# A change to a kernel

A Trainium2 kernel in raw Bass. Each change is traced through the code before it is run; then its result is given, and at the end why.

## The inputs

The reference program's inputs, by name, type and shape:

~~~text
x: float32 [32, 64, 128]
ctx_1024: float32 [32, 1601, 128]
L0_xattn_qkv_w: float32 [384, 128]
L0_xattn_qkv_b: float32 [384]
L0_xattn_sa_out_w: float32 [128, 128]
L0_xattn_sa_out_b: float32 [128]
L0_xattn_in_proj_w: float32 [384, 128]
L0_xattn_in_proj_b: float32 [384]
L0_xattn_mha_out_w: float32 [128, 128]
L0_xattn_mha_out_b: float32 [128]
L0_xattn_lin1_w: float32 [512, 128]
L0_xattn_lin1_b: float32 [512]
L0_xattn_lin2_w: float32 [128, 512]
L0_xattn_lin2_b: float32 [128]
L0_xattn_ln1_g: float32 [128]
L0_xattn_ln1_b: float32 [128]
L0_xattn_ln2_g: float32 [128]
L0_xattn_ln2_b: float32 [128]
L0_xattn_ln3_g: float32 [128]
L0_xattn_ln3_b: float32 [128]
L0_attn_wq: float32 [128, 128]
L0_attn_w_down: float32 [128, 64]
L0_attn_wk_up: float32 [64, 128]
L0_attn_wv_up: float32 [64, 128]
L0_attn_wo: float32 [128, 128]
L0_ffn_gate_weight: float32 [32, 128]
L0_ffn_e_score_correction_bias: float32 [32]
L0_ffn_experts_gate_up: float32 [32, 128, 128]
L0_ffn_experts_down: float32 [32, 128, 64]
L0_ffn_shared_gate_w: float32 [128, 128]
L0_ffn_shared_up_w: float32 [128, 128]
L0_ffn_shared_down_w: float32 [128, 128]
L1_xattn_W_Q: float32 [128, 128]
L1_xattn_b_Q: float32 [128]
L1_xattn_W_K: float32 [128, 128]
L1_xattn_b_K: float32 [128]
L1_xattn_W_V: float32 [128, 128]
L1_xattn_b_V: float32 [128]
L1_xattn_W_O: float32 [128, 128]
L1_xattn_b_O: float32 [128]
L1_attn_Wq: float32 [128, 128]
L1_attn_bq: float32 [128]
L1_attn_Wk: float32 [128, 128]
L1_attn_bk: float32 [128]
L1_attn_Wv: float32 [128, 128]
L1_attn_bv: float32 [128]
L1_attn_Wo: float32 [128, 128]
L1_attn_bo: float32 [128]
L1_attn_Ws1: float32 [128, 64]
L1_attn_bs1: float32 [64]
L1_attn_Ws2: float32 [64, 1]
L1_attn_bs2: float32 [1]
L1_ffn_W_in: float32 [2040, 128]
L1_ffn_b_in: float32 [2040]
L1_ffn_W_out: float32 [128, 2040]
~~~

## The kernel

This version passes the check below. Parts that the changes do not touch are left out, as marked.

~~~python
from contextlib import ExitStack
import numpy as np
import concourse.bass as bass
from concourse import mybir
ALU = mybir.AluOpType
ACT = mybir.ActivationFunctionType
AX = mybir.AxisListType
F32 = mybir.dt.float32
BF16 = mybir.dt.bfloat16
B, S, D, NK = 32, 64, 128, 1601
N = B * S
CH = 512
NC = N // CH
# ... lines 14 to 18 left out
TREES, NODES, INNER, LEAVES = 8, 255, 127, 128
FF = 512
SEL_K = 16
RAW = 96
ROWS = 98
HALF = 50
PAD = 9
TILE = 128
KTILES = [(t * TILE, min(TILE, NK - t * TILE)) for t in range(-(-NK // TILE))]
BIG = 3e38
SLOTS = 4
# ... lines 30 to 37 stand in the diff
        self.d = D // heads
        self.hg = heads // 4
        self.W = heads * S
# ... lines 41 to 45 left out
        col = 0
# ... lines 47 to 56 left out
        self.rows = self.pair * (self.d + 1)
        self.tiles = KTILES if cross else [(0, S)]
        per_exp = 1024 // self.W
# ... lines 60 to 79 stand in the diff
    def number_jobs(self):
        self.job_at, self.filled, self.freed, self.owner = {}, {}, {}, []
        count = {"act": 0, "dve": 0}
# ... lines 83 to 91 left out
        for b, kind, n in ((0, "K", 4), (0, "V", 4), (1, "K", 4), (0, "M", len(self.mjobs)), (0, "R", 1)):
            for j in range(n):
                number(b, kind, j)
        for b in range(B):
            for kind, j in self.order:
                if kind in AHEAD:
# ... lines 98 to 106 stand in the diff
    def emptied_before(self, job):
        need = {}
        for at in self.job_at[job]:
            if at >= self.work_banks:
# ... lines 111 to 114 left out
XA0 = Attention("xa0", 8, True)
SA0 = Attention("sa0", 16, False, masked=True, values_k=64)
XA1 = Attention("xa1", 16, True)
# ... lines 118 to 131 left out
W_COLS = _o
# ... lines 133 to 143 left out
def kernel_body(nc, xT, ctxT, wpack, bpack, experts, picks, trees, outT):
    ROUTED = nc.dram_tensor("routed", (E, N), F32, kind="Internal").ap()
    ctx = ExitStack()
    with ctx:
        def sb(name, shape, dt):
            return ctx.enter_context(nc.sbuf_tensor(name, shape, dt))
        sems = {}
        def sem(name):
            if name not in sems:
                sems[name] = ctx.enter_context(nc.semaphore(name))
            return sems[name]
        ps = ctx.enter_context(nc.psum_tensor("ps", [128, 8, 512], F32))
        W = sb("W", [128, W_COLS], F32)
        WB = sb("WB", [128, B_COLS], BF16)
        X = sb("X", [128, N], F32)
        T = sb("T", [128, N], F32)
        ABO = sb("ABO", [128, 8192], F32)
        A = ABO[:, 0:N]
        Bt = ABO[:, N:2 * N]
        C = sb("C", [128, N], F32)
        QS = sb("QS", [128, 4, N], BF16)
# ... lines 165 to 170 stand in the diff
        QW = sb("QW", [128, 8, 8 * S], BF16)
        HM = sb("HM", [128, 2], BF16)
        Pb = sb("Pb", [128, 4, 1024], F32)
        VS = sb("VS", [128, 2, 8 * 3 * PAD], F32)
        OE = sb("OE", [128, 2, 4 * S], F32)
        BV = sb("BV", [128, 4], F32)
        MX = sb("MX", [128, 2, 32], F32)
        MG = sb("MG", [128, 2, 8], F32)
        MH = sb("MH", [128, 2, 16, 2], BF16)
# ... lines 180 to 185 left out
        def w(name, a=0, b=None, rows=128):
            o, n = W_AT[name]
            return W[0:rows, o + a:o + (n if b is None else b)]
        def wb(name, rows=128):
            o, n = B_AT[name]
            return WB[0:rows, o:o + n]
        def bias(name, rows=128):
# ... lines 193 to 210 left out
        def layernorm(role, eng, call, src, dst, ready, gain=None, shift=None, banks_ready=None):
# ... lines 212 to 279 left out
            if role == "dve":
# ... lines 281 to 286 left out
                dve_reciprocal(2)
                dve_scale(0)
                dve_reciprocal(3)
# ... lines 290 to 308 stand in the diff
                        row, c0 = 64 * h, 32 * g + 16 * h
                        if kind == "q":
                            pair = parts[c0:c0 + 16, 0:1, :].broadcast_to([16, 2, N])
                        else:
                            pair = parts[c0:c0 + 16, :, :]
                        eng.dma_start(stacked[row:row + 32, g, :], pair).then_inc(stacked_s, 16)
                        eng.dma_start(stacked[row + 34:row + 50, g, :], parts[c0:c0 + 16, order[2], :]).then_inc(stacked_s, 16)
            return stacked_s, (call + 1) * 16 * 16
        def project_split(role, eng, call, weights, bname, ready, parts, bank=lo_bank):
            pe_s, hi_s, lo_s = sem("proj_sum"), sem("proj_hi"), sem("proj_lo")
            n = call * NC
            for c in range(NC):
# ... lines 321 to 323 left out
                if role == "act":
                    eng.wait_ge(pe_s, n + c + 1)
                    nc.scalar.activation(ck(parts[:, 0, :], c), bank(c), ACT.Identity,
                                         bias=bias(bname)).then_inc(hi_s, 1)
                if role == "dve":
                    eng.wait_ge(hi_s, n + c + 1)
# ... lines 330 to 335 stand in the diff
        def cross_attention(role, eng, att, part, bname, inputs_ready=None, banks_ready=None):
# ... lines 337 to 343 stand in the diff
            scores, exps, pv, oev, own = (sem(f"cross_{k}") for k in ("scores", "exps", "pv", "oev", "own"))
# ... lines 345 to 364 stand in the diff
            def banks_free(job):
                for by, count in att.emptied_before(job).items():
                    eng.wait_ge(freed[by], XA0.total[by] * past + count)
# ... lines 368 to 371 left out
            def unit(b, x):
                return b * NE + x
            def score_banks(b, x):
                first, last = sorted((2 * unit(b, x) + i) % att.score_banks for i in range(2))
                return ps[:, first:last + 1:last - first, :]
            def buffer(b, x):
                return unit(b, x) % 4
            def pe_keys(b, j):
# ... lines 380 to 445 stand in the diff
                    eng.wait_ge(*emptied((b, "V", 3), "act"))
                    if b:
                        eng.wait_ge(oev, items + b)
                    else:
                        eng.wait_ge(vones, 2 * past + 2)
                eng.wait_ge(exps, units + unit(b, x) + 1)
                for ti, tile in enumerate(att.exps[x]):
                    _, n = att.tiles[tile]
                    for r, quad, h0, nh, v0, oc in att.groups:
# ... lines 455 to 461 stand in the diff
            def pe_value_bias():
                for r, quad, h0, nh, v0, oc in att.groups:
                    m = nh * (att.d + 1)
                    mm = nc.tensor.matmul(ps[32 * quad:32 * quad + m, SUM, r:r + 1], w(f"{t}_vb", v0, v0 + m),
                                          w("mean", 0, 1), start=True, stop=True, skip_group_check=True,
                                          tile_position=(0, 32 * quad))
                mm.then_inc(bv_rows, 1)
            def pe_value_bias_out():
                eng.wait_ge(bv_cols, past + 1)
                for r in range(2):
                    mm = nc.tensor.matmul(ps[:, SUM, 8:9], w(f"{t}_o", r * D, (r + 1) * D), BV[:, r:r + 1],
                                          start=(r == 0), stop=(r == 1))
# ... lines 474 to 490 stand in the diff
            def act_values(b, j):
                job = (b, "V", j)
                if j == 0 and b >= 2:
                    eng.wait_ge(pv, units + (b - 1) * NE)
# ... lines 495 to 497 left out
                nc.scalar.activation(
                    V[0:n, b % 2, ts[0]:ts[0] + len(ts), 0:att.NV].rearrange("p t (h e) -> p t h e", h=att.H)[:, :, :, 0:att.d],
                    work(job)[0:n, 0:len(ts) * D].rearrange("p (t h e) -> p t h e", t=len(ts), h=att.H),
                    ACT.Copy).then_inc(freed["act"], 1)
            def act_output(b):
                eng.wait_ge(pv, units + (b + 1) * NE)
                if att.pair == 1:
                    nc.scalar.activation(Oall[:, b, :], ps[:, SUM, 0:att.NO], ACT.Copy).then_inc(oev, 1)
                else:
                    if b >= 2:
                        eng.wait_ge(own, 3 * (b - 1))
                    nc.scalar.activation(OE[:, b % 2, :], ps[:, SUM, 0:2 * att.NO], ACT.Copy).then_inc(oev, 1)
            def pool_own(b):
# ... lines 511 to 515 left out
                eng.wait_ge(oev, items + b + 1)
                nc.gpsimd.tensor_tensor(out, both[:, :, 0, :], mine[0], ALU.mult).then_inc(own, 1)
# ... lines 518 to 528 stand in the diff
                eng.wait_ge(*emptied(job, "act"))
                nc.vector.scalar_tensor_tensor(keys(b)[:, 1, c0:c0 + n], work(job)[:, 0:n], bias(f"bk{t[-1]}"),
                                               keys(b)[:, 0, c0:c0 + n], ALU.add, ALU.subtract).then_inc(freed["dve"], 1)
            def dve_maxima(b, j):
                job = (b, "M", j)
                g, c0, n = att.mjobs[j]
                eng.wait_ge(*filled_with(job))
                if j == 0 and b >= 2:
                    eng.wait_ge(negm, items + b - 1)
                first, last = att.banks(job)[0], att.banks(job)[-1]
# ... lines 539 to 556 stand in the diff
                nc.vector.scalar_tensor_tensor(MH[:, b % 2, 0:att.units, 0], top, -2.0, top, ALU.mult, ALU.add).then_inc(mx, 1)
                eng.wait_ge(mx, 2 * items + 2 * b + 2)
                nc.vector.scalar_tensor_tensor(MH[:, b % 2, 0:att.units, 1], top, -1.0, MH[:, b % 2, 0:att.units, 0],
                                               ALU.mult, ALU.subtract).then_inc(negm, 1)
# ... lines 561 to 578 stand in the diff
                else:
                    eng.wait_ge(*filled_with((b - 3, "V", len(att.vjobs) - 1)))
                eng.dma_start(context(b), ctxT[b]).then_inc(s_ctx[b % 3], 16)
            def sp_stack(b):
# ... lines 583 to 599 stand in the diff
                        pe_keys(0, j)
                    if role == "act":
                        act_keys(0, j)
                    if role == "dve":
                        dve_keys_low(0, j)
                if role == "sp":
# ... lines 606 to 612 stand in the diff
                    pe_values(0, j)
                pe_value_bias_out()
# ... lines 615 to 656 left out
            if role == "dve":
                eng.wait_ge(*banks_ready)
                nc.vector.memset(ps[:, SUM, :], 0.0).then_inc(ready, 1)
                eng.wait_ge(bv_rows, past + 1)
                nc.vector.tensor_copy(BV[:, 0:2], ps[:, SUM, 0:2]).then_inc(bv_cols, 1)
                eng.wait_ge(bv_out, past + 1)
                nc.vector.tensor_tensor(BV[:, 2:3], ps[:, SUM, 8:9], bias(bname), ALU.add)
                for j in range(4):
                    dve_keys_low(1, j)
# ... lines 666 to 697 stand in the diff
                if att.pair == 2:
                    pool_own(B - 1)
            if role == "sp":
# ... lines 701 to 709 left out
        def self_attention(role, eng, att, q_stacked, k_stacked, src, banks_ready):
            pairs, kk, rows = B // 2, att.values_k, HALF + 1
            past = 1 if att is SA1 else 0
            Oall = ABO[:, 0:B * att.NO].rearrange("p (b o) -> p b o", b=B)
            filled, mx, negm, qbuilt = (sem(f"self_{k}") for k in ("filled", "mx", "negm", "qbuilt"))
            scores, exps, pv, oev, ready = (sem(f"self_{k}") for k in ("scores", "exps", "pv", "oev", "ready"))
            freed = {"act": sem("self_freed_act"), "dve": sem("self_freed_dve")}
            before = pairs * past
            mask_rows = (sem("mask_rows"), 16 * (4 + 16 * past))
            half = [slice(64 * h, 64 * h + rows) for h in range(2)]
# ... lines 720 to 733 left out
            def work(job):
                return ps[:, 4 + (filled_at[job] - 1) % 4, :]
# ... lines 736 to 744 left out
            def queries(p, u):
                return QW[:, p % 4 * 2 + u, :]
# ... lines 747 to 750 left out
                nc.tensor.matmul(work(("V", p, 0))[:, 0:att.NV], src[0:kk, 2 * p * S:(2 * p + 2) * S],
                                 w(f"{att.name}_v", rows=kk), start=True, stop=True).then_inc(filled, 1)
            def pe_maxima(p):
# ... lines 754 to 756 left out
                for u in range(2):
                    for g in range(4):
                        for h in range(2):
                            mm = nc.tensor.matmul(work(("M", p, h))[:, (u * 4 + g) * S:(u * 4 + g + 1) * S],
                                                  queries(p, u)[half[h], g * 128:(g + 1) * 128],
                                                  KSA[half[h], g, tokens(p, u)], start=True, stop=True,
                                                  tile_position=(64 * h, 0))
                mm.then_inc(filled, 2)
            def pe_shift_rows(p):
                eng.wait_ge(negm, before + p + 1)
                for u in range(2):
                    bank_free(("R", p, u))
                    for g in range(4):
                        for h in range(2):
                            row = 32 + 64 * h
                            mm = nc.tensor.matmul(work(("R", p, u))[row:row + 2, g * 128:(g + 1) * 128],
                                                  MH[:, p % 2, h * 8 + u * 4 + g, :], wb("ident16"),
                                                  start=True, stop=True, tile_position=(0, row))
# ... lines 775 to 789 left out
            def pe_product(p):
# ... lines 791 to 796 left out
                for r, i, quad, head, v0, oc in att.products():
                    for u in range(2):
                        mm = nc.tensor.matmul(
# ... lines 800 to 803 left out
                            tile_position=(64 * u, 32 * quad))
# ... lines 805 to 836 left out
            def dve_shift(p):
# ... lines 838 to 841 left out
                top = MX[:, p % 2, 0:16]
# ... lines 843 to 846 left out
            def dve_shift_rows(p):
                eng.wait_ge(*filled_with(("R", p, 1)))
                nc.vector.tensor_copy(queries(p, 1)[96:98, :], work(("R", p, 1))[96:98, :]).then_inc(freed["dve"], 1)
            def pool_queries(p):
                if p >= 4:
                    eng.wait_ge(scores, before + p - 3)
                for u in range(2):
                    if before + p + u:
                        eng.wait_ge(qbuilt, 2 * before + 2 * p + u)
                    nc.gpsimd.tensor_tensor(
                        queries(p, u)[0:64 + rows, :].rearrange("p (g h q) -> p g h q", g=4, h=2),
                        QS[0:64 + rows, :, tokens(p, u)].unsqueeze(2).broadcast_to([64 + rows, 4, 2, S]),
                        HM[0:64 + rows, :].unsqueeze(1).unsqueeze(3).broadcast_to([64 + rows, 4, 2, S]), ALU.mult
                        ).then_inc(qbuilt, 1)
            if role == "pe":
# ... lines 862 to 868 stand in the diff
                pe_maxima(1)
                pe_shift_rows(0)
# ... lines 871 to 919 left out
        def attention_out(role, eng, att, call, wname, den, bname, dst, residual):
# ... lines 921 to 937 left out
            def part(c):
# ... lines 939 to 1230 left out
            def unit(sweep, item, cc):
                return (item + sweep * NI) * 2 + cc
# ... lines 1233 to 1560 left out
        def program(role, eng):
            first_w, stream, rest_w = sem("loaded_first"), sem("loaded_stream"), sem("loaded_rest")
            if role == "sp":
                eng.dma_start(W[:, 0:W_EARLY], wpack[:, 0:W_EARLY]).then_inc(first_w, 16)
                load_context(role, eng, XA0, 0)
                eng.dma_start(X[:, :], xT).then_inc(stream, 16)
                eng.dma_start(W[:, W_EARLY:], wpack[:, W_EARLY:]).then_inc(rest_w, 16)
                eng.dma_start(WB[:, :], bpack).then_inc(rest_w, 16)
                load_context(role, eng, XA0, 1)
            if role == "dve":
                nc.vector.memset(epst[:, :], EPS).then_inc(sem("eps_set"), 1)
                nc.vector.memset(HM[:, :], 0.0).then_inc(sem("half_zero"), 1)
# ... lines 1573 to 1580 stand in the diff
            keys_out = cross_attention(role, eng, XA0, "first", "bo0")
            if role == "pe":
                eng.wait_ge(stream, 16)
            s = layernorm(role, eng, 0, X, T, None, banks_ready=keys_out)
# ... lines 1585 to 1592 stand in the diff
            s = dense_ff(role, eng, s)
            s = layernorm(role, eng, 3, A, T, s, gain="g3", shift="b3")
            s = add_to_stream(role, eng, s)
            if role == "sp":
                eng.wait_ge(sem("cross_scores"), B * XA0.NE)
                for stacked, line in ((KSA, "krow"), (QS, "qrow")):
                    for row in (HALF, 64 + HALF):
                        eng.dma_start(stacked[row:row + 1, :, :].rearrange("a g (b q) -> a (g b) q", b=B),
                                      wb(line, rows=1).unsqueeze(1).broadcast_to([1, 4 * B, S])).then_inc(sem("mask_rows"), 16)
                eng.wait_ge(sem("half_zero"), 1)
                (hm2, _), (hm4, _) = B_AT["hm2"], B_AT["hm4"]
                for row in (0, 64):
# ... lines 1605 to 1614 stand in the diff
                for c in range(NC):
                    eng.wait_ge(s[0], s[1] + c)
                    nc.tensor.matmul(lo_bank(c)[0:64, :], w("down"), ck(T, c), start=True, stop=True).then_inc(lat_pe, 1)
            if role == "act":
                for c in range(NC):
# ... lines 1620 to 1626 stand in the diff
            s = attention_out(role, eng, SA0, 1, "sa0_o", "den16", None, X, X)
            s = layernorm(role, eng, 5, X, T, s)
            s = moe_stage(role, eng, s)
            if role == "pe":
                eng.wait_ge(s[0], NC)
            if role == "sp":
# ... lines 1633 to 1648 stand in the diff
            mask_dmas(role, eng, "act", [(1, HALF), (1, 64 + HALF), (0, 64 + HALF)])
            k_stacked = split_halves(role, eng, 1, k_lo, KSA, "k", (0, 1))
            self_attention(role, eng, SA1, q_stacked, k_stacked, T, (k_lo[0], k_lo[1] + NC - 1))
            s = attention_out(role, eng, SA1, 3, "sa1_o", "den16", "s_bo", X, X)
# ... lines 1653 to 1678 left out
    for r, quad, h0, nh, v0, oc in att.groups:
# ... lines 1680 to 1688 left out
    for r, quad, h0, nh, v0, oc in att.groups:
# ... lines 1690 to 1696 left out
    for r, quad, h0, nh, v0, oc in att.groups:
# ... lines 1698 to 1723 left out
    wp = np.zeros((128, W_COLS), z)
# ... lines 1725 to 1779 left out
    for r, quad, h0, nh, v0, oc in SA0.groups:
# ... lines 1781 to 1839 left out
    rows = np.arange(RAW) % 32
    for hg, dd in ((2, 16), (4, 8)):
        heads = (rows[:, None] // dd == np.arange(hg)[None, :]).astype(z)
# ... lines 1843 to 1852 left out
        args.append(nc.dram_tensor(name, a.shape, mybir.dt.from_np(a.dtype), kind="ExternalInput").ap())
# ... lines 1854 to 1857 left out
~~~

## The check

Each version is built for the chip and then run in the instruction-level simulator with its race detector on. The run must end, and the outputs must be finite and agree with the reference within bounds. A version can fail by a data race, a semaphore race, a deadlock, NaN or inf, wrong values, a read of memory that it has not written, or a refusal by the build. The simulator fills memory that was never written with NaN and refuses most reads of bytes that still belong to an earlier tile. The race detector takes semaphore waits and drains, with what follows from them, as order. Queue order serves between TensorE's matmuls and transposes, except in the row-tile case below; on another engine it does not order a compute instruction's write after an earlier compute instruction's read, whatever the distance. It also counts as data races, when nothing orders them, two engines on one PSUM bank and 32-partition quadrant, reads included; two matmuls from different row tiles of one tiling mode into one bank and quadrant; and two Pool instructions in which different Q7 cores both read or both write the same 16 partitions, the cores being counted from each operand's start partition. A wait on an engine's compute instruction covers its earlier compute instructions. Most reads of SBUF or PSUM bytes last written under another tensor's name are refused, padding included.

## Change 1, to the kernel above

~~~diff
--- before.py
+++ after.py
@@ -30,8 +30,7 @@
 ORDERS = {
     16: ("M0 K0 K1 H0 H1 P-1 S0 M1 K2 K3 S1 H2 H3 V0 M2 S2 V1 M3 S3 M4 P0 M5 S4 P1 M6 S5 M7 P2 M8 S6 M9 P3 P4 S7 "
          "M10 P5 M11 S8 M12 P6 P7 M13 S9 V2 M14 S10 M15 P8 P9 S11 V3 P10 R0 P11 S12 "),
-    8: ("P-1 M0 M1 K0 K1 K2 H0 K3 V0 H1 H2 H3 M2 S0 M3 V1 M4 S1 M5 S2 M6 M7 M8 P0 P1 M9 S3 M10 M11 S4 M12 V2 M13 "
-         "S5 M14 S6 V3 M15 P2 P3 P4 R0 P5 ")}
+    8: ("M0 K0 H0 K1 P-1 H1 S0 M1 K2 H2 K3 S1 V0 V1 H3 M2 S2 P0 M3 P1 M4 S3 V2 M5 S4 M6 P2 M7 S5 V3 P3 P4 P5 R0 S6 ")}
 class Attention:
     def __init__(self, name, heads, cross, masked=False, values_k=D):
         self.name, self.H, self.cross, self.masked, self.values_k = name, heads, cross, masked, values_k
@@ -60,20 +59,22 @@
         self.exps = [list(range(i, min(i + per_exp, len(self.tiles)))) for i in range(0, len(self.tiles), per_exp)]
         self.NE = len(self.exps)
         self.units = heads // 2
-        self.halved = heads == 16
+        self.single = cross and heads == 8
         q4 = 402
         self.kchunks = [(c * q4, min(q4, NK - c * q4)) for c in range(4)] if cross else []
         self.vjobs = [list(range(i, min(i + 4, len(self.tiles)))) for i in range(0, len(self.tiles), 4)]
-        self.mjobs = [(u, c0, n) for u in range(4) for c0, n in self.kchunks]
+        self.mjobs = [(u, c0, n) for u in range(2 if self.single else 4) for c0, n in self.kchunks]
         self.scale = 1.0 / float(np.sqrt(self.d))
         if cross:
-            self.score_banks, self.sum_bank, self.work_banks = (3, 3, 4) if self.halved else (4, 4, 3)
-            self.stacks = 16 if self.halved else 12
+            self.score_banks, self.sum_bank, self.work_banks = 3, 3, 4
+            self.stacks = 8
             self.order = [(t[0], int(t[1:])) for t in ORDERS[heads].split()]
             self.number_jobs()
             self.late = sum(1 for kind, j in self.order if kind == "P" and j < 0)
     def columns(self, head):
-        return (head // 2 % 2 * 8 + head // 4 * 2 + head % 2) * S if self.halved else head * S
+        return (head // 2 % 2 * 8 + head // 4 * 2 + head % 2) * S
+    def probabilities(self, head, ti):
+        return head % 2 * 512 + ti * 256 + head // 2 * S if self.single else self.columns(head)
     def products(self):
         return [(r, i, quad, h0 + i, v0 + i * (self.d + 1) + h0 // 2 * PAD, r * S)
                 for r in range(2) for i in range(self.pair) for gr, quad, h0, nh, v0, oc in self.groups if gr == r]
@@ -98,9 +99,9 @@
                     number(b + AHEAD[kind], kind, j)
         self.total = dict(count)
     def banks_of(self, job):
-        return 2 if job[1] == "M" and self.halved else 1
+        return 2 if job[1] == "M" else 1
     def emptied_by(self, job):
-        return {"K": ["act", "dve"], "V": ["act"], "M": ["dve"], "R": ["act", "dve"] if self.halved else ["act"]}[job[1]]
+        return {"K": ["act", "dve"], "V": ["act"], "M": ["dve"], "R": ["act", "dve"]}[job[1]]
     def banks(self, job):
         first = 8 - self.work_banks
         return sorted(first + at % self.work_banks for at in self.job_at[job])
@@ -165,6 +166,8 @@
         HL = sb("HL", [128, 2, N], BF16)
         HLQ = ABO[:, 2 * N:3 * N].bitcast(BF16).rearrange("p (a n) -> p a n", a=2)
         CT = sb("CT", [128, 2, NK], F32)
+        CL = sb("CL", [128, NK], BF16)
+        WS = sb("WS", [128, 2, 2, D], BF16)
         KST = sb("KST", [128, 3, 4, NK], BF16)
         KSA = KST[:, :, :, :].rearrange("p a g k -> p (a g k)")[:, 0:4 * N].rearrange("p (g n) -> p g n", g=4)
         V = sb("V", [128, 2, len(KTILES), 144], F32)
@@ -290,19 +293,11 @@
                 for c in range(1, NC):
                     dve_scale(c)
             return out_s, n + 1
-        def split_rows(role, eng, call, done, stacked, kind, by_act):
-            stacked_s = sem(f"stacked_{kind}")
-            if role in ("sp", "act"):
-                eng.wait_ge(done[0], done[1] + NC - 1)
-                for g in by_act if role == "act" else [g for g in range(4) if g not in by_act]:
-                    for p, part in enumerate((0, 0, 1)):
-                        eng.dma_start(stacked[32 * p:32 * p + 32, g, :],
-                                      HLQ[32 * g:32 * g + 32, part, :]).then_inc(stacked_s, 16)
-            return stacked_s, (call + 1) * 12 * 16
         def split_halves(role, eng, call, done, stacked, kind, by_act=()):
             stacked_s = sem(f"halves_{kind}")
             parts, order = (HLQ, (0, 0, 1)) if kind == "q" else (HL, (0, 1, 0))
             if role == "sp" or role == "act" and by_act:
+                eng.wait_ge(sem("ones_set"), 4)
                 eng.wait_ge(done[0], done[1] + NC - 1)
                 for g in by_act if role == "act" else [g for g in range(4) if g not in by_act]:
                     for h in range(2):
@@ -330,6 +325,18 @@
                     nc.vector.scalar_tensor_tensor(ck(parts[:, 1, :], c), bank(c), bias(bname), ck(parts[:, 0, :], c),
                                                    ALU.add, ALU.subtract).then_inc(lo_s, 1)
             return lo_s, n + 1
+        def split_weights(role, eng, att, call):
+            hi_s, lo_s = sem("weights_hi"), sem("weights_lo")
+            if role == "pool":
+                eng.wait_ge(sem("ones_set"), 4)
+            values = w(f"{att.name}_v").rearrange("p (h e) -> p h e", e=att.d + 1)[:, :, 0:att.d]
+            for k, full in enumerate((w(f"{att.name}_k").rearrange("p (h e) -> p h e", e=att.d), values)):
+                hi, lo = [WS[:, k, part, :].rearrange("p (h e) -> p h e", e=att.d) for part in range(2)]
+                if role == "act":
+                    nc.scalar.activation(hi, full, ACT.Copy).then_inc(hi_s, 1)
+                if role == "pool":
+                    eng.wait_ge(hi_s, 2 * call + k + 1)
+                    nc.gpsimd.tensor_tensor(lo, full, hi, ALU.subtract).then_inc(lo_s, 1)
         def load_context(role, eng, att, item):
             if role == "sp":
                 eng.dma_start(CT[:, item, :], ctxT[item]).then_inc(sem(f"cross_ctx{item}"), 16)
@@ -337,7 +344,7 @@
             t, NE = att.name, att.NE
             Oall = (ABO[:, N:N + B * att.NO] if att.H == 8 else ABO[:, 0:B * att.NO]).rearrange("p (b o) -> p b o", b=B)
             s_ctx = [sem(f"cross_ctx{i}") for i in range(3)]
-            s_kst = [sem(f"{t}_kst{i}") for i in range(3)]
+            s_kst = [[sem(f"{t}_kst{i}_groups{p}") for p in range(2)] for i in range(3)]
             freed = {"act": sem("cross_freed_act"), "dve": sem("cross_freed_dve")}
             filled = sem(f"{t}_filled")
             mx, negm, qbuilt = (sem(f"cross_{k}") for k in ("mx", "negm", "qbuilt"))
@@ -345,20 +352,27 @@
             ready, vones, bv_rows, bv_cols, bv_out = (sem(f"cross_{k}") for k in ("ready", "vones", "bvr", "bvc", "bvo"))
             past = 1 if att is XA1 else 0
             items = B * past
+            shifts = slice(32, 34), slice(96, 98)
             units = B * XA0.NE * past
             spare = T if past else A
             SUM = att.sum_bank
             half = [slice(64 * h, 64 * h + HALF) for h in range(2)]
-            def heads(x):
-                return x.rearrange("p (h e) -> p h e", e=att.d + 1)[:, :, 0:att.d]
             def keys(b):
                 return C[:, :].bitcast(BF16).rearrange("p (a n) -> p a n", a=2) if b % 2 else HL
             def context(b):
                 return CT[:, b % 3, :] if b % 3 < 2 else spare[:, 0:NK]
+            def context_hi(b):
+                return context(b).bitcast(BF16).rearrange("p (n t) -> p n t", t=2)[:, :, 1]
+            def context_lo(b):
+                if b % 3 == 2:
+                    return CL[:, :]
+                return ABO[:, 3 * N:4 * N].bitcast(BF16)[:, b % 3 * N:b % 3 * N + NK]
+            def lowered(b):
+                return sem("cross_low"), items + b + 1
             def context_in(b):
                 return s_ctx[b % 3], 16 * (len(range(b % 3, B, 3)) * past + b // 3 + 1)
-            def kst_landed(b):
-                return s_kst[b % 3], (b // 3 + 1) * att.stacks * 16
+            def kst_landed(b, p):
+                return s_kst[b % 3][p], (b // 3 + 1) * att.stacks * 16
             def work(job):
                 banks = att.banks(job)
                 return ps[:, banks[0], :] if len(banks) == 1 else ps[:, banks[0]:banks[1] + 1:banks[1] - banks[0], :]
@@ -380,66 +394,78 @@
                 job = (b, "K", j)
                 c0, n = att.kchunks[j]
                 if j == 0:
-                    eng.wait_ge(*context_in(b))
+                    eng.wait_ge(*(lowered(b) if b else context_in(b)))
                 banks_free(job)
-                nc.tensor.matmul(work(job)[:, 0:n], w(f"{t}_k"), context(b)[:, c0:c0 + n],
-                                 start=True, stop=True).then_inc(filled, 1)
+                if b:
+                    for i, (wp, moving) in enumerate(((0, context_hi(b)), (1, context_hi(b)), (0, context_lo(b)))):
+                        mm = nc.tensor.matmul(work(job)[:, 0:n], WS[:, 0, wp, :], moving[:, c0:c0 + n],
+                                              start=(i == 0), stop=(i == 2))
+                else:
+                    mm = nc.tensor.matmul(work(job)[:, 0:n], w(f"{t}_k"), context(b)[:, c0:c0 + n], start=True, stop=True)
+                mm.then_inc(filled, 1)
             def pe_values(b, j):
                 job = (b, "V", j)
+                if b == 0 and j == 0:
+                    eng.wait_ge(sem("weights_lo"), 2 * past + 2)
+                    eng.wait_ge(*lowered(0))
                 banks_free(job)
                 for i, tile in enumerate(att.vjobs[j]):
                     k0, n = att.tiles[tile]
-                    mm = nc.tensor.matmul(heads_out(work(job)[0:n, i * D:(i + 1) * D]), context(b)[:, k0:k0 + n],
-                                          heads(w(f"{t}_v")), start=True, stop=True)
+                    for k, (still, wp) in enumerate(((context_hi(b), 0), (context_hi(b), 1), (context_lo(b), 0))):
+                        mm = nc.tensor.matmul(work(job)[0:n, i * D:(i + 1) * D], still[:, k0:k0 + n],
+                                              WS[:, 1, wp, :], start=(k == 0), stop=(k == 2))
                 mm.then_inc(filled, 1)
-            def heads_out(x):
-                return x.rearrange("p (h e) -> p h e", e=att.d)
+            def queries(b, h, g):
+                return QS[half[h], g, b * S:(b + 1) * S]
             def pe_maxima(b, j):
                 job = (b, "M", j)
-                g, c0, n = att.mjobs[j]
-                if j == 0:
-                    eng.wait_ge(qbuilt, items + b + 1)
-                    eng.wait_ge(*kst_landed(b))
+                u, c0, n = att.mjobs[j]
+                if j == 0 and not att.single:
+                    eng.wait_ge(qbuilt, b + 1)
+                if j in (0, len(att.mjobs) // 2):
+                    eng.wait_ge(*kst_landed(b, 2 * j // len(att.mjobs)))
                 banks_free(job)
-                if att.halved:
-                    for h in range(2):
-                        mm = nc.tensor.matmul(work(job)[:, h, 0:n], QW[half[h], b % 3, g * 128:(g + 1) * 128],
-                                              KST[half[h], b % 3, g, c0:c0 + n], start=True, stop=True,
+                for h in range(2):
+                    if att.single:
+                        for i in range(2):
+                            g = 2 * u + i
+                            mm = nc.tensor.matmul(work(job)[64 * i:64 * i + 64, h, 0:n], queries(b, h, g),
+                                                  KST[half[h], b % 3, g, c0:c0 + n], start=True, stop=True,
+                                                  skip_group_check=True, tile_position=(64 * h, 64 * i))
+                    else:
+                        mm = nc.tensor.matmul(work(job)[:, h, 0:n], QW[half[h], b % 3, u * 128:(u + 1) * 128],
+                                              KST[half[h], b % 3, u, c0:c0 + n], start=True, stop=True,
                                               tile_position=(64 * h, 0))
-                else:
-                    mm = nc.tensor.matmul(work(job)[:, 0:n], QW[0:RAW, b % 3, g * 128:(g + 1) * 128],
-                                          KST[0:RAW, b % 3, g, c0:c0 + n], start=True, stop=True)
                 mm.then_inc(filled, 1)
             def pe_shift_rows(b, j):
                 job = (b, "R", j)
                 if j == 0:
                     eng.wait_ge(negm, items + b + 1)
                 banks_free(job)
-                for g in range(4):
-                    for h in range(2) if att.halved else (None,):
-                        unit_at, row = (g, 96) if h is None else (2 * g + h, 32 + 64 * h)
-                        mm = nc.tensor.matmul(work(job)[row:row + 2, g * 128:(g + 1) * 128], MH[:, b % 2, unit_at, :],
+                for u in range(att.units // 2):
+                    for h in range(2):
+                        row = 32 + 64 * h
+                        mm = nc.tensor.matmul(work(job)[row:row + 2, u * 128:(u + 1) * 128], MH[:, b % 2, 2 * u + h, :],
                                               wb("ident16"), start=True, stop=True, tile_position=(0, row))
                 mm.then_inc(filled, 1)
             def pe_scores(b, x):
                 if x == 0:
                     for by in att.freed[(b, "R", 0)]:
                         eng.wait_ge(*emptied((b, "R", 0), by))
-                emptied_exp = unit(b, x) - (1 if att.score_banks == 3 else 2)
+                emptied_exp = unit(b, x) - 1
                 if emptied_exp >= 0:
                     eng.wait_ge(exps, units + emptied_exp + 1)
                 out = score_banks(b, x)
                 for ti, tile in enumerate(att.exps[x]):
                     k0, n = att.tiles[tile]
                     for g in range(4):
-                        if att.halved:
-                            for h in range(2):
-                                mm = nc.tensor.matmul(out[0:n, h, g * 128:(g + 1) * 128], KST[half[h], b % 3, g, k0:k0 + n],
-                                                      QW[half[h], b % 3, g * 128:(g + 1) * 128], start=True, stop=True,
-                                                      tile_position=(64 * h, 0))
-                        else:
-                            mm = nc.tensor.matmul(out[0:n, ti, g * 128:(g + 1) * 128], KST[0:ROWS, b % 3, g, k0:k0 + n],
-                                                  QW[0:ROWS, b % 3, g * 128:(g + 1) * 128], start=True, stop=True)
+                        for h in range(2):
+                            if att.single:
+                                col, wide, moving = ti * 256 + g * S, S, queries(b, h, g)
+                            else:
+                                col, wide, moving = g * 128, 128, QW[half[h], b % 3, g * 128:(g + 1) * 128]
+                            mm = nc.tensor.matmul(out[0:n, h, col:col + wide], KST[half[h], b % 3, g, k0:k0 + n], moving,
+                                                  start=True, stop=True, tile_position=(64 * h, 0))
                 mm.then_inc(scores, 1)
             def pe_product(b, x):
                 if x == 0:
@@ -455,7 +481,7 @@
                         m = nh * (att.d + 1)
                         mm = nc.tensor.matmul(
                             ps[32 * quad:32 * quad + m, SUM, oc:oc + nh * S], V[0:n, b % 2, tile, v0:v0 + m],
-                            Pb[0:n, buffer(b, x), ti * att.W + att.columns(h0):ti * att.W + att.columns(h0) + nh * S],
+                            Pb[0:n, buffer(b, x), att.probabilities(h0, ti):att.probabilities(h0, ti) + nh * S],
                             start=(tile == 0 and r == 0), stop=(tile == len(att.tiles) - 1),
                             skip_group_check=True, tile_position=(0, 32 * quad))
                 mm.then_inc(pv, 1)
@@ -474,17 +500,18 @@
                 mm.then_inc(bv_out, 1)
             def act_exp(b, x):
                 n = att.tiles[att.exps[x][0]][1]
-                banks = len(att.exps[x]) * att.W // 512
+                wide = len(att.exps[x]) * att.W // 2
                 if unit(b, x) >= 4:
                     eng.wait_ge(pv, units + unit(b, x) - 3)
                 eng.wait_ge(scores, units + unit(b, x) + 1)
-                nc.scalar.activation(Pb[0:n, buffer(b, x), 0:banks * 512].rearrange("p (a c) -> p a c", a=banks),
-                                     score_banks(b, x)[0:n, 0:banks, :], ACT.Exp, scale=att.scale).then_inc(exps, 1)
+                nc.scalar.activation(Pb[0:n, buffer(b, x), :].rearrange("p (a c) -> p a c", a=2)[:, :, 0:wide],
+                                     score_banks(b, x)[0:n, :, 0:wide], ACT.Exp, scale=att.scale).then_inc(exps, 1)
             def act_keys(b, j):
                 job = (b, "K", j)
                 c0, n = att.kchunks[j]
                 if j == 0 and b >= 2:
-                    eng.wait_ge(*kst_landed(b - 2))
+                    for p in range(2):
+                        eng.wait_ge(*kst_landed(b - 2, p))
                 eng.wait_ge(*filled_with(job))
                 nc.scalar.activation(keys(b)[:, 0, c0:c0 + n], work(job)[:, 0:n], ACT.Identity, bias=bias(f"bk{t[-1]}")
                                      ).then_inc(freed["act"], 1)
@@ -518,11 +545,17 @@
                 nc.gpsimd.tensor_tensor(both[:, :, 1, :], both[:, :, 1, :], mine[1], ALU.mult).then_inc(own, 1)
                 eng.wait_ge(own, 3 * b + 2)
                 nc.gpsimd.tensor_tensor(out, out, both[:, :, 1, :], ALU.add).then_inc(own, 1)
+            def shift_rows(b, h):
+                if att.single:
+                    return QS[shifts[h], :, b * S:(b + 1) * S]
+                return QW[shifts[h], b % 3, :]
+            def found_rows(job, h):
+                rows = work(job)[shifts[h], 0:att.W // 2]
+                return rows.rearrange("p (g q) -> p g q", g=4) if att.single else rows
             def act_shift_rows(b):
                 job = (b, "R", 0)
                 eng.wait_ge(*filled_with(job))
-                row = 32 if att.halved else 96
-                nc.scalar.activation(QW[row:row + 2, b % 3, :], work(job)[row:row + 2, :], ACT.Copy).then_inc(freed["act"], 1)
+                nc.scalar.activation(shift_rows(b, 0), found_rows(job, 0), ACT.Copy).then_inc(freed["act"], 1)
             def dve_keys_low(b, j):
                 job = (b, "K", j)
                 c0, n = att.kchunks[j]
@@ -539,18 +572,14 @@
                 if last - first > 1:
                     nc.vector.reduce_max(MX[:, b % 2, 2 * j:2 * j + 1], ps[:, first, 0:n], AX.X)
                     nc.vector.reduce_max(MX[:, b % 2, 2 * j + 1:2 * j + 2], ps[:, last, 0:n], AX.X).then_inc(freed["dve"], 1)
-                elif att.halved:
+                else:
                     nc.vector.reduce_max(MX[:, b % 2, 2 * j:2 * j + 2], work(job)[:, :, 0:n], AX.X).then_inc(freed["dve"], 1)
-                else:
-                    nc.vector.reduce_max(MX[:, b % 2, j:j + 1], work(job)[:, 0:n], AX.X).then_inc(freed["dve"], 1)
             def dve_shift(b):
                 eng.wait_ge(*emptied((b, "M", len(att.mjobs) - 1), "dve"))
                 top = MG[:, b % 2, 0:att.units]
-                if att.halved:
-                    nc.vector.reduce_max(top.rearrange("p (g h) -> p g h", h=2),
-                                         MX[:, b % 2, :].rearrange("p (g c h) -> p g h c", g=4, h=2), AX.X).then_inc(mx, 1)
-                else:
-                    nc.vector.reduce_max(top, MX[:, b % 2, 0:16].rearrange("p (g c) -> p g c", g=4), AX.X).then_inc(mx, 1)
+                nc.vector.reduce_max(top.rearrange("p (g h) -> p g h", h=2),
+                                     MX[:, b % 2, 0:2 * len(att.mjobs)].rearrange("p (g c h) -> p g h c", c=4, h=2), AX.X
+                                     ).then_inc(mx, 1)
                 eng.wait_ge(mx, 2 * items + 2 * b + 1)
                 if b >= 2:
                     eng.wait_ge(*filled_with((b - 2, "R", 0)))
@@ -561,18 +590,21 @@
             def dve_shift_rows(b):
                 job = (b, "R", 0)
                 eng.wait_ge(*filled_with(job))
-                nc.vector.tensor_copy(QW[96:98, b % 3, :], work(job)[96:98, :]).then_inc(freed["dve"], 1)
+                nc.vector.tensor_copy(shift_rows(b, 1), found_rows(job, 1)).then_inc(freed["dve"], 1)
             def pool_queries(b):
                 if b >= 3:
                     eng.wait_ge(scores, units + (b - 2) * NE)
                 if b:
-                    eng.wait_ge(qbuilt, items + b)
-                rows = 64 + HALF if att.halved else RAW
-                mask = HM[0:rows, :] if att.halved else wb("hm2", rows=rows)
+                    eng.wait_ge(qbuilt, b)
+                rows = 64 + HALF
                 nc.gpsimd.tensor_tensor(
                     QW[0:rows, b % 3, :].rearrange("p (g h q) -> p g h q", g=4, h=2),
                     QS[0:rows, :, b * S:(b + 1) * S].unsqueeze(2).broadcast_to([rows, 4, 2, S]),
-                    mask.unsqueeze(1).unsqueeze(3).broadcast_to([rows, 4, 2, S]), ALU.mult).then_inc(qbuilt, 1)
+                    HM[0:rows, :].unsqueeze(1).unsqueeze(3).broadcast_to([rows, 4, 2, S]), ALU.mult).then_inc(qbuilt, 1)
+            def pool_context_low(b):
+                eng.wait_ge(*context_in(b))
+                nc.gpsimd.tensor_tensor(context_lo(b), context(b), context_hi(b), ALU.subtract
+                                        ).then_inc(sem("cross_low"), 1)
             def sp_context(b):
                 if b == 2:
                     eng.wait_ge(sem("proj_sum"), NC * (past + 1))
@@ -583,17 +615,12 @@
                 eng.wait_ge(*emptied((b, "K", 3), "dve"))
                 if b >= 3:
                     eng.wait_ge(scores, units + (b - 2) * NE)
-                if att.halved:
-                    for g in range(4):
-                        for h in range(2):
-                            a, c0 = 64 * h, 32 * g + 16 * h
-                            eng.dma_start(KST[a:a + 32, b % 3, g, :], keys(b)[c0:c0 + 16, :, 0:NK]).then_inc(s_kst[b % 3], 16)
-                            eng.dma_start(KST[a + 34:a + 50, b % 3, g, :], keys(b)[c0:c0 + 16, 0, 0:NK]).then_inc(s_kst[b % 3], 16)
-                else:
-                    for p, term in enumerate((0, 1, 0)):
-                        for g in range(4):
-                            eng.dma_start(KST[32 * p:32 * p + 32, b % 3, g, :], keys(b)[32 * g:32 * g + 32, term, 0:NK]
-                                          ).then_inc(s_kst[b % 3], 16)
+                for g in range(4):
+                    landed = s_kst[b % 3][g // 2]
+                    for h in range(2):
+                        a, c0 = 64 * h, 32 * g + 16 * h
+                        eng.dma_start(KST[a:a + 32, b % 3, g, :], keys(b)[c0:c0 + 16, :, 0:NK]).then_inc(landed, 16)
+                        eng.dma_start(KST[a + 34:a + 50, b % 3, g, :], keys(b)[c0:c0 + 16, 0, 0:NK]).then_inc(landed, 16)
             if part == "first":
                 for j in range(4):
                     if role == "pe":
@@ -606,7 +633,9 @@
                     sp_stack(0)
                 return emptied((0, "K", 3), "dve")
             if role == "pe":
-                eng.wait_ge(sem("ones_set"), 2 + past)
+                eng.wait_ge(sem("ones_set"), 4)
+                if att.single:
+                    eng.wait_ge(*inputs_ready)
                 eng.wait_ge(ready, past + 1)
                 pe_value_bias()
                 for j in range(4):
@@ -666,32 +695,36 @@
                 for j in range(len(att.mjobs)):
                     dve_maxima(0, j)
                 dve_shift(0)
-                if att.halved:
-                    dve_shift_rows(0)
+                dve_shift_rows(0)
                 for b in range(B):
                     for kind, j in att.order:
                         if kind == "M" and b + 1 < B:
                             dve_maxima(b + 1, j)
                             if j == len(att.mjobs) - 1:
                                 dve_shift(b + 1)
-                        if kind == "R" and att.halved and b + 1 < B:
+                        if kind == "R" and b + 1 < B:
                             dve_shift_rows(b + 1)
                         if kind == "H" and b + 2 < B:
                             dve_keys_low(b + 2, j)
             if role == "pool":
-                eng.wait_ge(sem("ones_set"), 2 + past)
                 for u in range(2):
                     if u:
                         eng.wait_ge(vones, 2 * past + 1)
                     nc.gpsimd.memset(V[:, u, :, 0:att.NV].rearrange("p t (h e) -> p t h e", h=att.H)[:, :, :, att.d],
                                      1.0).then_inc(vones, 1)
+                pool_context_low(0)
+                pool_context_low(1)
                 eng.wait_ge(vones, 2 * past + 2)
-                eng.wait_ge(*inputs_ready)
-                pool_queries(0)
-                pool_queries(1)
+                if not att.single:
+                    eng.wait_ge(*inputs_ready)
+                    pool_queries(0)
+                    pool_queries(1)
+                pool_context_low(2)
                 for b in range(B):
+                    if b + 3 < B:
+                        pool_context_low(b + 3)
                     for kind, j in att.order:
-                        if kind == "M" and j == 0 and b + 2 < B:
+                        if kind == "M" and j == 0 and b + 2 < B and not att.single:
                             pool_queries(b + 2)
                         if kind == "P" and j == -1 and b and att.pair == 2:
                             pool_own(b - 1)
@@ -862,7 +895,6 @@
                 eng.wait_ge(sem("value_pads"), 1)
                 eng.wait_ge(*banks_ready)
                 pe_values(0)
-                eng.wait_ge(sem("ones_set"), 3)
                 eng.wait_ge(*k_stacked)
                 eng.wait_ge(*mask_rows)
                 pe_maxima(0)
@@ -1573,8 +1605,10 @@
                 nc.vector.memset(VS[:, :, :].rearrange("p u (g i e) -> p (u g) i e", g=8, i=3)[:, :, 1, :], 0.0
                                  ).then_inc(sem("value_pads"), 1)
             if role == "pool":
-                nc.gpsimd.memset(KST[96:98, :, :, :].rearrange("p a g k -> p (a g k)"), 1.0).then_inc(sem("ones_set"), 1)
-                nc.gpsimd.memset(QS[96:98, :, :].rearrange("p g n -> p (g n)"), 0.0).then_inc(sem("ones_set"), 1)
+                for rows in (slice(32, 34), slice(96, 98)):
+                    nc.gpsimd.memset(KST[rows, :, :, :].rearrange("p a g k -> p (a g k)"), 1.0).then_inc(sem("ones_set"), 1)
+                for rows in (slice(32, 64), slice(96, 128)):
+                    nc.gpsimd.memset(QS[rows, :, :].rearrange("p g n -> p (g n)"), 0.0).then_inc(sem("ones_set"), 1)
             if role == "act":
                 eng.wait_ge(sem("eps_set"), 1)
             eng.wait_ge(first_w, 16)
@@ -1585,8 +1619,9 @@
             s = diagonal_attention(role, eng, s)
             s = layernorm(role, eng, 1, A, T, s, gain="g1", shift="b1")
             eng.wait_ge(rest_w, 32)
+            split_weights(role, eng, XA0, 0)
             q_lo = project_split(role, eng, 0, w("c_wq"), "bq0", s, HLQ)
-            s = split_rows(role, eng, 0, q_lo, QS, "q", (2, 3))
+            s = split_halves(role, eng, 0, q_lo, QS, "q", (2, 3))
             cross_attention(role, eng, XA0, "rest", "bo0", s, (q_lo[0], q_lo[1] + NC - 1))
             s = attention_out(role, eng, XA0, 0, "xa0_o", "xa0_den", "bo0", A, T)
             s = layernorm(role, eng, 2, A, T, s, gain="g2", shift="b2")
@@ -1605,10 +1640,6 @@
                     eng.dma_start(HM[row:row + 32, :], bpack[0:32, hm2:hm2 + 2]).then_inc(sem("half_mask"), 16)
                     eng.dma_start(HM[row + 34:row + 50, :], bpack[0:16, hm4:hm4 + 2]).then_inc(sem("half_mask"), 16)
                     eng.dma_start(HM[row + HALF:row + HALF + 1, :], bpack[RAW:RAW + 1, hm4:hm4 + 2]).then_inc(sem("half_mask"), 16)
-            if role == "pool":
-                eng.wait_ge(sem("cross_scores"), B * XA0.NE)
-                nc.gpsimd.memset(KST[32:34, :, :, :].rearrange("p a g k -> p (a g k)"), 1.0).then_inc(sem("ones_set"), 1)
-                eng.wait_ge(sem("ones_set"), 3)
             s = layernorm(role, eng, 4, X, T, s)
             lat_pe, lat = sem("lat_pe"), sem("lat_out")
             if role == "pe":
@@ -1620,7 +1651,7 @@
                     eng.wait_ge(lat_pe, c + 1)
                     nc.scalar.activation(C[0:64, c * CH:(c + 1) * CH], lo_bank(c)[0:64, :], ACT.Copy).then_inc(lat, 1)
             q_lo = rotary(role, eng, 0, "sa0_q", D, T, (lat, 1), HLQ, A)
-            q_stacked = split_halves(role, eng, 0, q_lo, QS, "q")
+            q_stacked = split_halves(role, eng, 1, q_lo, QS, "q")
             k_lo = rotary(role, eng, 1, "sa0_k", 64, C, (lat, 1), HL, ABO[:, 3 * N:4 * N])
             k_stacked = split_halves(role, eng, 0, k_lo, KSA, "k", (2, 3))
             self_attention(role, eng, SA0, q_stacked, k_stacked, C, (k_lo[0], k_lo[1] + NC - 1))
@@ -1633,16 +1664,17 @@
                 eng.wait_ge(s[0], NC)
             load_context(role, eng, XA1, 0)
             load_context(role, eng, XA1, 1)
+            split_weights(role, eng, XA1, 1)
             keys_out = cross_attention(role, eng, XA1, "first", "bo1")
             s = layernorm(role, eng, 6, X, T, s, banks_ready=keys_out)
             q_lo = project_split(role, eng, 1, w("xa1_q"), "bq1", s, HLQ)
-            s = split_halves(role, eng, 1, q_lo, QS, "q", (2, 3))
+            s = split_halves(role, eng, 2, q_lo, QS, "q", (2, 3))
             cross_attention(role, eng, XA1, "rest", "bo1", s, (q_lo[0], q_lo[1] + NC - 1))
             s = attention_out(role, eng, XA1, 2, "xa1_o", "den16", "bo1", X, X)
             s = layernorm(role, eng, 7, X, T, s)
             s = choice_stage(role, eng, s)
             q_lo = project_split(role, eng, 2, w("sa1_q"), "s_bq", s, HLQ)
-            q_stacked = split_halves(role, eng, 2, q_lo, QS, "q")
+            q_stacked = split_halves(role, eng, 3, q_lo, QS, "q")
             if role == "pe":
                 eng.wait_ge(sem("ch_imp"), NC)
             k_lo = project_split(role, eng, 3, w("sa1_k"), "s_bk", (sem("ln_out"), 7 * NC + 1), HL, hi_bank)
~~~

### Trace

1. The diff, hunk by hunk:
   - `ORDERS[8]` is rewritten for eight M jobs.
   - `Attention` gets `single`; both cross attentions use score banks 0-2, SUM 3 and work banks 4-7, with `stacks = 8`; `probabilities` is new.
   - M takes two banks; R is emptied by act and dve.
   - `CL` and `WS` are new tensors; `split_rows` goes; `split_halves` waits `ones_set` 4; `split_weights` is new.
   - `s_kst` splits in two; `context_hi`, `context_lo` and `lowered` are new.
   - Values, and keys after item 0, become three bf16 matmuls; maxima, shift rows, scores and product are re-indexed.
   - `act_exp` goes to a two-half layout; shift rows go into QS for XA0; the dve reductions merge.
   - `pool_queries` becomes XA1 only; `pool_context_low` is new.
   - The memsets cover rows 32:34 and 96:98 of KST, and 32:64 and 96:128 of QS. The `halves_q` calls become 0..3.

2. Order string. W = 512, so `per_exp` = 2, and 13 tiles give NE = 7. The string has S0-S6, P-1..P5, K0-3, H0-3, V0-3, M0-7 and R0, each once. P-1 is the one late product.

3. Could the four work banks lock? Slots from x: M0 0,1; K0 2; K1 3; M1 4,5; K2 6; K3 7; V0 8; V1 9; M2 10,11; M3 12,13; M4 14,15; V2 16; M5 17,18; M6 19,20; M7 21,22; V3 23; R0 24.
   - K2 needs K0 emptied (H0), and K3 needs K1 (H1). Both stand before S0.
   - M2 needs K2 and K3; H3 stands before M2. M3 needs V0 and V1.
   - R0 needs slot 20, M6. The next item's M0 needs M7, K0 needs V3, K1 needs R0. Every dependency points backwards. `number_jobs` is partly left out; the old string also put V0 between H0 and H1.

4. Do the maxima land on the right heads? For u, i, h the output is `work(job)[64*i:64*i+64, h, 0:n]`, group g = 2u+i, head 2g+h.
   - MX gets columns 2j, 2j+1. For 8 jobs, `(g c h)` with c=4, h=2 is 16 columns, reduced to unit 2u+h of 4.
   - Shift rows put unit 2u+h at columns u*128 + i*64 + q = g*64 + q; `found_rows` reads 256 columns as g=4, q=64. That is the layout of `QS[shifts[h], :, b*S:(b+1)*S]`.
   - Bank h is touched by row tile 64h only, and i changes the quadrants. A pair of slots on banks 7 and 4 is sorted to 4, 7 in both the writer and `dve_maxima`.

5. Scores and product. Column `ti*256 + g*S` in bank h; exp copies two halves, 512 wide or 256 for the last tile (n = 65). `probabilities(head, ti)` = head%2*512 + ti*256 + head//2*64 matches. With d+1 = 17 only one head fits a 32-row quadrant, so nh = 1 and the 64 columns are contiguous. Row tiles 0 and 64 go to different banks; bank reuse between units passes through `exps`, one unit back.

6. QS in XA0 is now read by PE. Is it complete? PE waits `inputs_ready`: 4 groups × 2 halves × 2 DMAs × 16 = 256 = (0+1)*256. Rows 32:34 come from the memset, and PE waits `ones_set` 4. The DMAs write 0:32, 34:50, 64:96 and 98:114 after the same wait. The maxima multiply KST ones by QS zeros. act and dve write the rows only after R's `filled`, which covers the maxima of that item; scores of item b read other columns. S0 waits both emptiers of R.

7. The shift values stay in QS afterwards. Does self attention pick them up? `pool_queries` multiplies by HM, zeroed at rows 32, 33, 96, 97 and not written there by the HM DMAs. Finite values give zero. QS rows 50:64, formerly filled by `split_rows`, now come from the memset, so Pool's 0:114 reads are of written bytes.

8. The Pool memsets start at 32, 96, 32, 96. Core 0 takes partitions 32-47 or 96-111 in each, and core 1 takes only the QS remainders. The Trainium skill's GPSIMD page says consecutive Pool instructions are no barrier between cores; `split_weights` makes Pool wait `ones_set` 4 before operands starting at 0. Any Pool work inside the left-out diagonal stage is not printed.

9. KST counts: each `landed` gets 2 groups × 2 × 2 = 8 DMAs, 128, equal to `stacks * 16`. Maxima wait at j 0 and 4 (XA0), 0 and 8 (XA1), just when u enters groups 0 and 2. act waits both parts before overwriting keys.

10. `context_lo(b)`: who protects it? `sp_context(b)` waits for V(b-3, last) filled, so PE has finished with context and low half of b-3; Pool waits `context_in(b)`. Conversely context(b+3) waits V(b), and PE waited `lowered(b)` in `pe_keys(b, 0)` or `pe_values(0, 0)`. Values: XA0 1..32, XA1 33..64. WS is covered by `weights_lo` 2 and 4 before the first WS matmul, since V(0) is ahead of K(1).

11. Can Pool block for ever at `pool_context_low(b + 3)`? It needs V(b,3), filled in PE iteration b-1. K(b+2) in iteration b needs low(b+2), issued in Pool iteration b-1. Pool's queries for b+1 are built in iteration b-1 too. No ring, even if the SP stacks item b+2 first.

12. Aliasing of ABO[3N:4N]. XA0's Oall is N..3N, since NO = 128 gives 4096 columns; XA1's is 0..2N; HLQ is 2N..3N. No overlap. In XA1, does Pool overtake the MoE stage's use of ABO? SP waits `s[0], NC` before `load_context`, and Pool waits that context. In XA0 contexts are loaded early; only `weights_hi`, after act's share of the diagonal stage and layernorm 1, holds Pool. Those bodies are left out.

13. Operands. The high half is a step-2 bf16 view with element-aligned starts; stationary and moving are both bf16 in SBUF. Pool touches SBUF only. Each tile's three matmuls start and finish a group before the next start in that bank, which fits the Trainium skill's PSUM page. Truncated high part plus rounded low part leaves about 2^-16 relative error. New space is 3202 + 1024 bytes; the total cannot be formed, as `W_COLS` is hidden.

14. PSUM handover: `ready` follows the projection's reads before SUM 3 is used. In the first part K0-K3 take banks 4-7, and layernorm 0 waits `keys_out`. `halves_q` targets 256, 512, 768 and 1024 match four calls in order.

15. Weighing: no printed line yields a fault. The riskiest new access is Pool's write of `context_lo` in ABO[3N:4N], closed by the V-filled wait in `sp_context`, `context_in`, and in XA1 SP's `s[0], NC`. What remains is the hidden use of that region before XA0, the space total, and the numeric bound. The forecast is a pass.

Verdict before the run: it passes the check (chance of passing: 77 in 100).

### Result

The version passed the check. It also gave the right result on a Trainium2 chip.

## Why change 1 passed

A near version read memory that it had not written, or went out of bounds:

~~~text
RuntimeError: Attempt to read data for sbuf tensor QS (id: 12) accessed memory that's partially uninitialized
~~~

From that version to this one:

~~~diff
--- before.py
+++ after.py
@@ -31,5 +31,5 @@
     16: ("M0 K0 K1 H0 H1 P-1 S0 M1 K2 K3 S1 H2 H3 V0 M2 S2 V1 M3 S3 M4 P0 M5 S4 P1 M6 S5 M7 P2 M8 S6 M9 P3 P4 S7 "
          "M10 P5 M11 S8 M12 P6 P7 M13 S9 V2 M14 S10 M15 P8 P9 S11 V3 P10 R0 P11 S12 "),
-    8: ("M0 M1 S0 P-1 K0 H0 K1 K2 K3 S1 H1 H2 H3 V0 V1 M2 S2 P0 M3 P1 M4 S3 V2 M5 S4 M6 P2 M7 S5 V3 P3 P4 P5 R0 S6 ")}
+    8: ("M0 K0 H0 K1 P-1 H1 S0 M1 K2 H2 K3 S1 V0 V1 H3 M2 S2 P0 M3 P1 M4 S3 V2 M5 S4 M6 P2 M7 S5 V3 P3 P4 P5 R0 S6 ")}
 class Attention:
     def __init__(self, name, heads, cross, masked=False, values_k=D):
@@ -298,4 +298,5 @@
             parts, order = (HLQ, (0, 0, 1)) if kind == "q" else (HL, (0, 1, 0))
             if role == "sp" or role == "act" and by_act:
+                eng.wait_ge(sem("ones_set"), 4)
                 eng.wait_ge(done[0], done[1] + NC - 1)
                 for g in by_act if role == "act" else [g for g in range(4) if g not in by_act]:
@@ -1607,4 +1608,5 @@
                 for rows in (slice(32, 34), slice(96, 98)):
                     nc.gpsimd.memset(KST[rows, :, :, :].rearrange("p a g k -> p (a g k)"), 1.0).then_inc(sem("ones_set"), 1)
+                for rows in (slice(32, 64), slice(96, 128)):
                     nc.gpsimd.memset(QS[rows, :, :].rearrange("p g n -> p (g n)"), 0.0).then_inc(sem("ones_set"), 1)
             if role == "act":
~~~

The weak point was QS between its two stacked halves. `split_halves` sends DMAs only to rows 0:32, 34:50, 64:96 and 98:114. The mask DMAs add rows 50 and 114. The removed `split_rows` had filled 0:96, so rows 51:64 were once written there.

XA0 now reads only the `half[h]` slices, but SA0's `pool_queries` reads `QS[0:64 + rows, ...]` with `rows = HALF + 1`, which is rows 0:115. Zeros in HM do not excuse the read of the gap.

The near version cleared QS only at 32:34 and 96:98, which left 51:64 unwritten. Its message names QS as partially uninitialized but not the instruction; the first SA0 `pool_queries` is the likely reader. The passing version clears `slice(32, 64), slice(96, 128)`. The two versions also differ in `ORDERS[8]`, but that string only reorders the same jobs, none of which writes QS rows 51:64. The rule, that unwritten bytes may as a rule not be read, comes from the check and the message.

The wider clear overlaps the DMA destinations 34:50 and 98:114, so `split_halves` also waits `eng.wait_ge(sem("ones_set"), 4)`, which covers all four memsets. The near version's two-row clears missed those rows. The wider clear without this wait is not run.

The trace in hindsight. The forecast was right. Step 7 decided it: it named rows 50:64, their former writer and the new memset. Step 6 put the DMAs behind the `ones_set` wait.

Step 7 is false in "Pool's 0:114 reads" for self attention: 64 + 51 gives rows 0:115. Row 114 has its mask DMA, so the closure stands.

Steps 3, 8, 12 and 13 leaned on left-out lines: part of `number_jobs`, the diagonal stage's Pool work, the value of `NO` and users of ABO, and `W_COLS`. The pass and the right result on the chip settle the space total, the numeric bound and the slot order; the race detector found nothing in the hidden ABO uses.

To carry over. When a change removes or narrows a writer of a tensor, list the rows left unwritten and check every later full-range read, masked rows included. If a clear is widened to fill them, check that it is ordered before the DMAs it now overlaps.
